# A change to a kernel

A Trainium2 kernel in raw Bass. Each change is traced through the code before it is run; then its result is given, and at the end why.

## The inputs

From the reference program:

~~~python
kernel_name = 'mk_xattn_ffn_d1_seqx_r8_53b102'
~~~

The reference program's inputs, by name, type and shape:

~~~text
x: float32 [32, 64, 512]
ctx_4096: float32 [32, 64, 512]
L0_xattn_Wq: float32 [512, 64]
L0_xattn_Wk: float32 [512, 64]
L0_xattn_Wv: float32 [512, 64]
L0_xattn_Wo: float32 [64, 512]
L0_xattn_bo: float32 [64]
L0_xattn_g: float32 [1, 64, 1]
L0_ffn_gamma: float32 [512]
L0_ffn_beta: float32 [512]
L0_ffn_w1: float32 [512, 512]
L0_ffn_b1: float32 [512]
L0_ffn_w3: float32 [512, 512]
L0_ffn_b3: float32 [512]
~~~

## The kernel

This version passes the check below. Parts that the changes do not touch are left out, as marked.

~~~python
from contextlib import ExitStack
import concourse.bass as bass
from concourse import mybir
F32 = mybir.dt.float32
F32R = mybir.dt.float32r
BF16 = mybir.dt.bfloat16
U32 = mybir.dt.uint32
I32 = mybir.dt.int32
ALU = mybir.AluOpType
ACT = mybir.ActivationFunctionType
AX = mybir.AxisListType.X
P = 128
EPS = 1e-5
QMAX = 127.0
MAGIC = 12582912.0
RSQRT_SEED = float(0x5F3759DF)
CONST_P = ["ident", "ident1", "hsel", "hsel1", "hsel2", "M0", "M0a", "M0b", "M1", "M1a", "M1b", "A0", "A1", "cT0", "cT1",
           "cA0", "cA1", "cA2", "cA3"]
CONST_V = ["r0", "r1", "r2", "r3", "identb", "magic", "neg_magic",
           "q_hi", "q_hi2", "q_lo", "q_sel", "k_hi", "k_hi2", "k_lo0", "k_lo1", "woT", "A_even", "A_odd"]
PREP_V = ["bn", "aggr"]
PREP_A = ["ctx_hi", "qn", "q_hi"]
PREP_P = ["ctx_lo", "q_lo"]
RES_V = ["x1", "bn", "aggr", "x1g"]
RSQRT_V = ["w_norm", "w_res", "w_prep", "shift", "seed"] + [f"{s}{i}" for i in range(3) for s in ("sq", "half", "y")] + ["nmr"]
Z_V = ["zb", "amax", "s", "inv"]
MM1_V = ["u", "ub"]
MM2_V = ["amax", "s", "inv", "f"]
MM1_A = ["quant", "hT"]
MM2_A = ["gelu", "quant", "hT"]
MM_T = ["hT", "mm"]
FW_V = ["amax0", "amax1", "amax2", "amax3", "s", "inv"]
FW_T = ["T0", "T1", "T2", "T3", "scale"]
S3_V = ["rz", "m0", "m1"]
S4_P = [f"{s}{i}" for i in range(2) for s in ("t1_", "t2_", "t3_", "y_")]
def lin(t, a, c):
    if isinstance(t, int) and t == 0:
        return c
    assert c >= 0
    return t * a + c
def of_group(t, g, per, n):
    return lin(t, 2 * per, g * per + n)
def of_batch(t, b, per, n):
    return lin(t, 4 * per, b * per + n)
def of_pair(t, g, per, n):
    return lin(t, per, (g // 2) * per + n)
def wait(eng, sem, value):
    if isinstance(value, int) and value <= 0:
        return
    eng.wait_ge(sem, value)
def held(eng, value):
    return value if isinstance(value, int) else eng.compute_val(value)
def xattn_ffn_kernel(nc, x, ctx, Wq, Wk, Wv, Wo, bo, g, gamma, beta, w1, b1, w3, b3, out):
    NB, C, N = x.shape
    HID = Wq.shape[0]
    H = HID // C
    NG = NB // 2
    NJ = N // P
    NP = HID // P
    FO = w1.shape[0] // P
    assert 2 * C == P and N == 512 and HID == 512 and FO == NJ
    GUARD = 64
    KQ, KK = GUARD + H, GUARD + 1
    S1_BANK = (0, 0, 1, 0, 1, 1, 0, 1)
    MW = P + 2
    with ExitStack() as es:
        def sb(name, shape, dt=F32):
            return es.enter_context(nc.sbuf_tensor(name, shape, dt))
        def ps(name, shape=(P, 512)):
            return es.enter_context(nc.psum_tensor(name, list(shape), F32))
        def sem(name):
            return es.enter_context(nc.semaphore(name))
        xg = x.rearrange("(g b) c n -> g (b c) n", b=2)
        cg = ctx.rearrange("(g b) c n -> g (b c) n", b=2)
        og = out.rearrange("(g b) c n -> g (b c) n", b=2)
        ident, identb = sb("ident", [P, P]), sb("identb", [P, P], BF16)
        hsel = sb("hsel", [P, HID])
        wraw = sb("wraw", [P, 3, NP, C])
        wo_raw = sb("wo_raw", [C, HID])
        woT = sb("woT", [P, NP, C])
        wqS, wkS = sb("wqS", [P, HID], F32R), sb("wkS", [P, HID], F32R)
        wqA = sb("wqA", [KQ, HID], F32R)
        wkA = [sb(f"wkA{i}", [KK, HID], F32R) for i in range(2)]
        Aext = sb("Aext", [KK, H, C + 1])
        boB, g8 = sb("boB", [P, C]), sb("g8", [P, 1])
        gammaB, betaB = sb("gammaB", [P, N]), sb("betaB", [P, N])
        b1B, b3B = sb("b1B", [P, N]), sb("b3B", [P, N])
        magic = sb("magic", [P, 2])
        fw_am, fw_s, fw_inv = (sb(name, [P, 2, FO]) for name in ("fw_am", "fw_s", "fw_inv"))
        wT = [sb(f"wT{i}", [P, NJ, N], BF16) for i in range(2)]
        swB = [sb(f"swB{i}", [P, N]) for i in range(2)]
        xin, cin = [sb(f"xin{i}", [P, N]) for i in range(2)], [sb(f"cin{i}", [P, N]) for i in range(2)]
        qn = sb("qn", [P, N])
        q_hi, q_lo = sb("q_hi", [P, N], F32R), sb("q_lo", [P, N], F32R)
        c_hi, c_lo = sb("c_hi", [P, N], F32R), sb("c_lo", [P, N], F32R)
        qS, cS = [sb(f"qS{i}", [P, N], F32R) for i in range(4)], [sb(f"cS{i}", [P, N], F32R) for i in range(4)]
# ... lines 97 to 100 left out
        FFN_COL, PREP_COL = 8, 9
# ... lines 102 to 108 left out
        V = [sb(f"V{i}", [P, 2, H, C]) for i in range(2)]
        fw_raw = [e[:, :, :] for e in Eq[2:4]]
        t1, t2, t3 = sb("t1", [P, 2, 4, C]), sb("t2", [P, 2, 2, C]), sb("t3", [P, 2, C])
        Y = [sb(f"Y{i}", [P, NJ, 2, C]) for i in range(2)]
# ... lines 113 to 124 left out
        A = [ps(f"A{i}") for i in range(2)]
        B = [ps(f"B{i}") for i in range(2)]
        U = [ps(f"U{i}") for i in range(2)]
        Gb = ps("Gb")
        X = ps("X")
        ld_attn, ld_ffn, ld_w = sem("ld_attn"), sem("ld_ffn"), [sem("ld_w1"), sem("ld_w3")]
        const_pool, const_t, const_v = sem("const_pool"), sem("const_t"), sem("const_v")
        fw_v, fw_q, fw_a, fw_t = sem("fw_v"), sem("fw_q"), sem("fw_a"), sem("fw_t")
        x_in, c_in = [sem(f"x_in{i}") for i in range(2)], [sem(f"c_in{i}") for i in range(2)]
        xr_in = [sem(f"xr_in{i}") for i in range(2)]
        stored = [sem(f"stored{i}") for i in range(2)]
# ... lines 136 to 148 left out
        def group_at(t, gr, steps, name):
            return of_group(t, gr, len(steps), steps.index(name) + 1)
        def batch_at(t, b, steps, name):
            return of_batch(t, b, len(steps), steps.index(name) + 1)
        def rsqrt_at(t, k, name):
            return group_at(t, k + 2, RSQRT_V, name)
        LOOP = 6
        RAMP_IN, RAMP_OUT = range(0, LOOP), range(NG - 2, NG + 5)
        TURNS = (NG - 2 - LOOP) // 2
        def whole(eng, iteration):
            for k in RAMP_IN:
                iteration(0, k)
            with eng.Fori(0, TURNS) as t:
                iteration(t, LOOP)
                iteration(t, LOOP + 1)
            for k in RAMP_OUT:
                iteration(0, k)
        def straight(t):
            return isinstance(t, int)
        def is_group(t, gr):
            return not straight(t) or 0 <= gr < NG
        def is_batch(t, b):
            return not straight(t) or 0 <= b < NB
        def last_group(t, gr):
            return straight(t) and gr == NG - 1
        def own_bank(t, gr):
            return straight(t) and gr >= NG - 3
        def ffn_bank(t, gr, i):
            return A[1 - i] if own_bank(t, gr) else X
        block = es.enter_context(nc.Block())
        @block.sync
        def _(sp):
            def attention_constants():
                for i, w in enumerate((Wq, Wk, Wv)):
                    sp.dma_start(wraw[:, i], w.rearrange("(p q) c -> q p c", q=P)).then_inc(ld_attn, 16)
                sp.dma_start(wo_raw[:, :], Wo).then_inc(ld_attn, 16)
            def ffn_constants():
                sp.dma_start(boB[:, :], bo.rearrange("(a c) -> a c", a=1).broadcast_to((P, C))).then_inc(ld_ffn, 16)
                for h in range(2):
                    sp.dma_start(g8[h * C:(h + 1) * C, :], g[0]).then_inc(ld_ffn, 16)
                for dst, src in ((gammaB, gamma), (betaB, beta), (b1B, b1), (b3B, b3)):
                    sp.dma_start(dst[:, :], src.rearrange("(a n) -> a n", a=1).broadcast_to((P, N))).then_inc(ld_ffn, 16)
            def iteration(t, k):
                if k >= 0 and is_group(t, k + 2):
                    wait(sp, prep_a, group_at(t, k, PREP_A, "q_hi"))
                    sp.dma_start(xin[k % 2][:, :], xg[lin(t, 2, k + 2)]).then_inc(x_in[k % 2], 16)
                if is_group(t, k - 2):
                    wait(sp, res_v, group_at(t, k - 4, RES_V, "x1"))
                    sp.dma_start(xr[k % 2][:, :], xg[lin(t, 2, k - 2)]).then_inc(xr_in[k % 2], 16)
                if is_group(t, k + 1):
                    gr = k + 1
                    moves = (("ctx_lo", c_hi, c_lo, cS, cA, c_moved), ("q_lo", q_hi, q_lo, qS, qA, q_moved))
                    split = {m[0]: held(sp, group_at(t, gr, PREP_P, m[0])) for m in moves}
                    used = [held(sp, of_batch(t, 2 * gr - 4 + h, 8, 8)) for h in range(2)]
                    for step, hi, lo, stack, aux, moved in moves:
                        wait(sp, prep_p, split[step])
                        for h in range(2):
                            wait(sp, s2_logits, used[h])
                            buf, rows = (2 * gr + h) % 4, slice(h * C, (h + 1) * C)
                            for dst, src in ((stack[buf][0:C, :], hi), (stack[buf][C:P, :], lo), (aux[buf][0:C, :], hi)):
                                sp.dma_start(dst.bitcast(F32), src[rows, :].bitcast(F32)).then_inc(moved[gr % 2], 16)
                if is_group(t, k - 5):
                    wait(sp, out_p, of_group(t, k - 5, 1, 1))
                    sp.dma_start(og[lin(t, 2, k - 5)], fo[(k - 5) % 2][:, :]).then_inc(stored[(k - 5) % 2], 16)
                if k >= 0 and is_group(t, k + 2):
                    transposed, split = held(sp, of_group(t, k, 1, 1)), held(sp, group_at(t, k, PREP_P, "ctx_lo"))
                    wait(sp, ctxT_t, transposed)
                    wait(sp, prep_p, split)
                    sp.dma_start(cin[k % 2][:, :], cg[lin(t, 2, k + 2)]).then_inc(c_in[k % 2], 16)
            for gr in range(2):
                sp.dma_start(xin[gr][:, :], xg[gr]).then_inc(x_in[gr], 16)
                sp.dma_start(cin[gr][:, :], cg[gr]).then_inc(c_in[gr], 16)
                if gr == 0:
                    attention_constants()
            for i, w in enumerate((w1, w3)):
                sp.dma_start(fw_raw[i], w.rearrange("(p q) n -> q p n", q=P)).then_inc(ld_w[i], 16)
            iteration(0, -1)
            ffn_constants()
            whole(sp, iteration)
            for s in stored:
                sp.wait_ge(s, 16 + 16 * NG // 2)
        @block.gpsimd
        def _(pool):
            pool.memset(ident[:, :], 0.0).then_inc(const_pool, 1)
            pool.wait_ge(const_pool, 1)
            pool.affine_select(out=ident[:, :], in_=ident[:, :], compare_op=ALU.not_equal, fill=1.0, base=0,
                               pattern=[[-1, P]], channel_multiplier=1).then_inc(const_pool, 1)
            pool.memset(hsel[:, :], 1.0).then_inc(const_pool, 1)
            pool.wait_ge(const_pool, 3)
            pool.affine_select(out=hsel[:, :], in_=hsel[:, :], compare_op=ALU.is_ge, fill=0.0, base=C * GUARD,
                               pattern=[[1, HID]], channel_multiplier=-C).then_inc(const_pool, 1)
            pool.wait_ge(const_pool, 4)
            pool.affine_select(out=hsel[:, :], in_=hsel[:, :], compare_op=ALU.is_ge, fill=0.0, base=C - 1 - C * GUARD,
                               pattern=[[-1, HID]], channel_multiplier=C).then_inc(const_pool, 1)
            def ended(name):
                pool.wait_ge(const_pool, CONST_P.index(name) + 1)
            for i in range(2):
                ended(("hsel2", "M0b")[i])
                pool.memset(Mblk[i][:, :, :], 0.0).then_inc(const_pool, 1)
                ended(f"M{i}")
                pool.memset(Mblk[i][0:C, :, P:P + 1], 1.0).then_inc(const_pool, 1)
# ... lines 250 to 264 left out
            def prep(t, gr):
                pool.wait_ge(prep_a, group_at(t, gr, PREP_A, "ctx_hi"))
                wait(pool, c_moved[(gr - 1) % 2], of_pair(t, gr - 1, 96, 96))
                pool.tensor_tensor(c_lo[:, :], cin[gr % 2][:, :], c_hi[:, :].bitcast(F32), ALU.subtract).then_inc(prep_p, 1)
                pool.wait_ge(prep_a, group_at(t, gr, PREP_A, "q_hi"))
                wait(pool, q_moved[(gr - 1) % 2], of_pair(t, gr - 1, 96, 96))
                pool.tensor_tensor(q_lo[:, :], qn[:, :], q_hi[:, :].bitcast(F32), ALU.subtract).then_inc(prep_p, 1)
            def heads(t, b, hf):
                v, gr = V[hf], b // 2
                def at(name):
                    return batch_at(t, b, S4_P, f"{name}_{hf}")
# ... lines 276 to 286 left out
            def residual(t, gr):
                pool.wait_ge(res_v, group_at(t, gr, RES_V, "x1"))
                wait(pool, out_p, of_group(t, gr - 2, 1, 1))
                pool.tensor_tensor(x1b[gr % 2][:, :], x1[:, :], b3B[:, :], ALU.add).then_inc(x1b_p, 1)
            def normalise(t, gr):
                pool.wait_ge(rsqrt_v, rsqrt_at(t, gr + 2, "y2"))
                wait(pool, yT_t, of_group(t, gr - 1, 1, 1))
                pool.tensor_tensor(yn[:, :, :], Y[gr % 2][:, :, :, :].rearrange("p j b c -> p (j b) c"),
                                   ry[:, 0:8].rearrange("p (a b) -> p a b", b=1).broadcast_to((P, 8, C)),
                                   ALU.mult).then_inc(yn_p, 1)
            def iteration(t, k):
                if straight(t) and k == 1:
                    pool.wait_ge(ld_ffn, 16 * 7)
                if is_group(t, k - 3):
                    normalise(t, k - 3)
                if is_batch(t, 2 * k - 4):
                    heads(t, 2 * k - 4, 1)
                if is_group(t, k + 1):
                    prep(t, k + 1)
                if is_group(t, k - 5):
                    gf = k - 5
                    pool.wait_ge(mm2_v, group_at(t, gf, MM2_V, "f"))
                    wait(pool, stored[gf % 2], of_pair(t, gf, 16, 16))
                    pool.tensor_tensor(fo[gf % 2][:, :], f[:, :], x1b[gf % 2][:, :], ALU.add).then_inc(out_p, 1)
                if is_batch(t, 2 * k - 3):
                    heads(t, 2 * k - 3, 0)
                if is_group(t, k - 3):
                    residual(t, k - 3)
                if is_batch(t, 2 * k - 3):
                    heads(t, 2 * k - 3, 1)
                if is_batch(t, 2 * k - 2):
                    heads(t, 2 * k - 2, 0)
            iteration(0, -2)
            iteration(0, -1)
            whole(pool, iteration)
        @block.scalar
        def _(act):
            def k_row(t, b):
                act.wait_ge(krow_ready, of_batch(t, b, 1, 1))
                wait(act, s2_logits, of_batch(t, b - 2, 8, 4))
                act.activation(wkA[b % 2][GUARD:KK, :], A[0][GUARD:KK, :], ACT.Copy).then_inc(krow_copied, 1)
            def q_rows(t, b):
                act.wait_ge(qrow_ready, of_batch(t, b, 1, 1))
                wait(act, s2_logits, of_batch(t, b - 4, 8, 8))
                act.activation(qA[b % 4][GUARD:KQ, :], A[1][GUARD:KQ, :], ACT.Copy).then_inc(qrow_copied, 1)
            def exp(t, b, n):
                dst = Ek[b % 2][:, n, :] if n < 4 else Eq[b % 4][:, n - 4, :]
                act.wait_ge(s2_logits, of_batch(t, b, 8, n + 1))
                if n == 0:
                    wait(act, gt_ready, of_batch(t, b - 2, 1, 1))
                if n == 4:
                    wait(act, u_ready, of_batch(t, b - 4, 8, 8))
                act.activation(dst, B[n % 2][:, :], ACT.Exp).then_inc(s2_exp, 1)
            def quantise(i, src, done):
                act.activation(qz[:, i, :], src, ACT.Identity, bias=magic[:, 0:1], scale=inv[:, i:i + 1]).then_inc(done, 1)
            def transposed(i, bank, done):
                act.activation(hT[:, i].rearrange("p j r -> p (j r)"), bank[:, :], ACT.Identity,
                               bias=magic[:, 1:2]).then_inc(done, 1)
            def ffn_weight_rows(i, p):
                if p == 0:
                    act.wait_ge(const_v, CONST_V.index("magic") + 1)
                    act.wait_ge(fw_v, (i + 1) * len(FW_V))
                act.activation(fw_raw[i][:, p, :], fw_raw[i][:, p, :], ACT.Identity, bias=magic[:, 0:1],
                               scale=fw_inv[:, i, p:p + 1]).then_inc(fw_q, 1)
            def ffn_weight_part(i, c):
                step = i * len(FW_T) + c + 1
                bank = U[(step - 1) % 2]
                act.wait_ge(fw_t, step)
                if c < NJ:
                    act.activation(wT[i][:, c, :], bank[:, :], ACT.Identity, bias=magic[:, 1:2]).then_inc(fw_a, 1)
                else:
                    act.activation(swB[i][:, :], bank[:, :], ACT.Copy).then_inc(fw_a, 1)
            def quantise_z(t, gr):
                act.wait_ge(z_v, group_at(t, gr, Z_V, "inv"))
                quantise(0, zb[:, :], mm1_a)
            def transposed_z(t, gr):
                act.wait_ge(mm1_t, group_at(t, gr, MM_T, "hT"))
                transposed(0, ffn_bank(t, gr, 0), mm1_a)
            def gelu(t, gr):
                act.wait_ge(mm1_v, group_at(t, gr, MM1_V, "ub"))
                act.activation(h2[:, :], ub[:, :], ACT.Gelu).then_inc(mm2_a, 1)
            def even_slot(t, k, n):
# ... lines 369 to 374 left out
                if n == 1 and is_group(t, gp):
                    act.wait_ge(c_in[gp % 2], of_pair(t, gp, 16, 16))
                    wait(act, c_moved[(gp - 1) % 2], of_pair(t, gp - 1, 96, 96))
                    act.activation(c_hi[:, :], cin[gp % 2][:, :], ACT.Copy).then_inc(prep_a, 1)
                if n == 2 and is_group(t, g2) and not last_group(t, g2):
                    quantise_z(t, g2)
                if n == 3 and is_group(t, gp):
                    act.wait_ge(rsqrt_v, rsqrt_at(t, gp - 2, "nmr"))
                    wait(act, prep_p, group_at(t, gp - 1, PREP_P, "q_lo"))
                    act.activation(qn[:, :], xin[gp % 2][:, :], ACT.Identity, bias=nmr[:, 0:1],
                                   scale=ry[:, PREP_COL:PREP_COL + 1]).then_inc(prep_a, 1)
                if n == 4 and is_group(t, gp):
                    wait(act, q_moved[(gp - 1) % 2], of_pair(t, gp - 1, 96, 96))
                    act.activation(q_hi[:, :], xin[gp % 2][:, :], ACT.Identity, bias=nmr[:, 0:1],
                                   scale=ry[:, PREP_COL:PREP_COL + 1]).then_inc(prep_a, 1)
                if n == 5 and is_group(t, g2) and not last_group(t, g2):
# ... lines 391 to 403 left out
                if n == 3 and is_group(t, g2) and not last_group(t, g2):
                    gelu(t, g2)
                if n == 0 and last_group(t, g2 + 1):
                    quantise_z(t, g2 + 1)
                if n == 2 and last_group(t, g2 + 1):
                    transposed_z(t, g2 + 1)
                if n == 6 and is_group(t, g2):
                    act.wait_ge(mm2_v, group_at(t, g2, MM2_V, "inv"))
                    quantise(1, h2[:, :], mm2_a)
            def iteration(t, k):
                for h, extras in ((0, even_slot), (1, odd_slot)):
                    b1_, b2_, b3_ = (2 * k + h - d for d in range(3))
                    for n in range(8):
                        if n == 5 and is_batch(t, b1_):
                            k_row(t, b1_)
                        if is_batch(t, b2_):
                            exp(t, b2_, n)
                            if n == 0:
                                q_rows(t, b2_)
                        if n == 2 and is_batch(t, b3_):
                            act.wait_ge(gt_ready, of_batch(t, b3_, 1, 1))
                            wait(act, m_ready, of_batch(t, b3_ - 1, 1, 1))
                            act.activation(GTs[:, :], Gb[0:KK, :], ACT.Copy).then_inc(gt_copied, 1)
                        extras(t, k, n)
                        if straight(t) and 2 * k + h in (0, 1) and n >= 4:
                            ffn_weight_rows(h, n - 4)
                        if straight(t) and 2 * k + h in (1, 2) and n >= 3:
                            ffn_weight_part(2 * k + h - 1, n - 3)
            iteration(0, -2)
            iteration(0, -1)
            whole(act, iteration)
        @block.vector
        def _(dve):
            def const(name, ins):
                ins.then_inc(const_v, 1)
            def ffn_weight_max(i, p):
                if p == 0:
                    dve.wait_ge(ld_w[i], 16)
                dve.tensor_reduce(fw_am[:, i, p:p + 1], fw_raw[i][:, p, :], AX, ALU.max,
                                  apply_absolute_value=True).then_inc(fw_v, 1)
            def ffn_weight_scales(i):
                base = i * len(FW_V)
                dve.wait_ge(fw_v, base + FO)
                dve.tensor_scalar(fw_s[:, i, :], fw_am[:, i, :], 1.0 / QMAX, 1e-8, ALU.mult, ALU.max).then_inc(fw_v, 1)
                dve.wait_ge(fw_v, base + FO + 1)
                dve.reciprocal(fw_inv[:, i, :], fw_s[:, i, :]).then_inc(fw_v, 1)
            def constants():
                dve.wait_ge(const_pool, CONST_P.index("hsel2") + 1)
                const("identb", dve.tensor_copy(identb[:, :], ident[:, :]))
                const("magic", dve.memset(magic[:, 0:1], MAGIC))
                const("neg_magic", dve.memset(magic[:, 1:2], -MAGIC))
                for i, (S, lows) in enumerate(((wqS, [wqA]), (wkS, wkA))):
                    dve.wait_ge(const_t, i + 1)
                    const("hi", dve.tensor_copy(S[0:C, :], A[i][0:C, :]))
                    const("hi2", dve.tensor_copy(S[C:P, :], A[i][0:C, :]))
                    dve.wait_ge(const_v, CONST_V.index("q_hi" if i == 0 else "k_hi") + 1)
                    for lo in lows:
                        const("lo", dve.tensor_tensor(lo[0:C, :], A[i][0:C, :], S[0:C, :].bitcast(F32), ALU.subtract))
                    if i == 0:
                        const("q_sel", dve.tensor_copy(wqA[GUARD:KQ, :], hsel[GUARD:KQ, :]))
                dve.wait_ge(const_t, 3)
                const("woT", dve.tensor_copy(woT[:, :, :], B[0][:, 0:NP * C].rearrange("p (q c) -> p q c", q=NP)))
                for p in range(FO):
                    ffn_weight_max(0, p)
                ffn_weight_scales(0)
                dve.wait_ge(const_t, 4)
                dve.wait_ge(const_pool, len(CONST_P))
                for i in range(2):
                    const("A_h", dve.tensor_scalar(Aext[0:C, i::2, 0:C], U[i][0:C, 0:NP * C].rearrange("p (q c) -> p q c", q=NP),
                                                   float(C) ** -0.5, None, ALU.mult))
            def rsqrt(t, k, *names):
                for name in names:
                    if not name.startswith("w_"):
                        dve.wait_ge(rsqrt_v, rsqrt_at(t, k, RSQRT_V[RSQRT_V.index(name) - 1]))
                    if name == "w_norm":
                        if is_group(t, k - 2):
                            dve.wait_ge(norm_v, of_group(t, k - 2, 1, 1))
                        ins = dve.tensor_scalar(rw[:, 0:8], n2[:, :], 1e-24, None, ALU.max)
                    elif name == "w_res":
                        if is_group(t, k - 3):
                            dve.wait_ge(res_v, group_at(t, k - 3, RES_V, "aggr"))
                        ins = dve.tensor_scalar(rw[:, FFN_COL:FFN_COL + 1], fmv[:, 1:2], 1.0 + EPS, EPS * EPS,
                                                ALU.mult, ALU.add)
                    elif name == "w_prep":
                        if is_group(t, k + 2):
                            dve.wait_ge(prep_v, group_at(t, k + 2, PREP_V, "aggr"))
                        ins = dve.tensor_scalar(rw[:, PREP_COL:PREP_COL + 1], pmv[:, 1:2], EPS, None, ALU.add)
                    elif name == "shift":
                        if is_group(t, k + 1):
                            wait(dve, prep_a, group_at(t, k + 1, PREP_A, "q_hi"))
                        if is_group(t, k - 3):
                            dve.wait_ge(yn_p, of_group(t, k - 3, 1, 1))
                        ins = dve.tensor_scalar(ry[:, :].bitcast(U32), rw[:, :].bitcast(U32), 1, None,
                                                ALU.logical_shift_right)
                    elif name == "seed":
                        ins = dve.tensor_scalar(ry[:, :].bitcast(I32), ry[:, :].bitcast(I32), -1.0, RSQRT_SEED,
                                                ALU.mult, ALU.add)
                    elif name.startswith("sq"):
                        ins = dve.tensor_tensor(rt[:, :], ry[:, :], ry[:, :], ALU.mult)
                    elif name.startswith("half"):
                        ins = dve.scalar_tensor_tensor(rt[:, :], rt[:, :], -0.5, rw[:, :], ALU.mult, ALU.mult)
                    elif name.startswith("y"):
                        ins = dve.scalar_tensor_tensor(ry[:, :], rt[:, :], 1.5, ry[:, :], ALU.add, ALU.mult)
                    else:
                        ins = dve.scalar_tensor_tensor(nmr[:, :], pmv[:, 0:1], -1.0, ry[:, PREP_COL:PREP_COL + 1],
                                                       ALU.mult, ALU.mult)
                    ins.then_inc(rsqrt_v, 1)
            def maximum(t, b, n):
                bank = A[S1_BANK[n]]
                dve.wait_ge(s1_logits, of_batch(t, b, 8, n + 1))
                if n < 4:
                    if n == 0:
                        wait(dve, krow_ready, of_batch(t, b - 2, 1, 1))
                    dve.tensor_reduce(nmk[b % 2][:, n:n + 1], bank[:, :], AX, ALU.max, negate=True).then_inc(s1_max, 1)
                else:
                    if n == 4:
                        wait(dve, qrow_ready, of_batch(t, b - 2, 1, 1))
                    dve.tensor_reduce(nmq[b % 2][:, n - 4, :], bank[:, :].rearrange("p (h d) -> p h d", h=H), AX,
                                      ALU.max, negate=True).then_inc(s1_max, 1)
            def m_normalise(t, b):
                dve.wait_ge(m_ready, of_batch(t, b, 1, 1))
                wait(dve, s3_v, batch_at(t, b - 1, S3_V, "m1"))
                m = Gb[:, 0:NP * (C + 1)].rearrange("p (q c) -> p q c", q=NP)
                dve.reciprocal(rz[:, :], m[:, :, C]).then_inc(s3_v, 1)
                dve.wait_ge(s3_v, batch_at(t, b, S3_V, "rz"))
                wait(dve, u_ready, of_batch(t, b - 2, 8, 8))
                for h in range(2):
                    rows = slice(h * C, (h + 1) * C)
                    dve.tensor_tensor(Mblk[b % 2][rows, :, rows], m[rows, :, 0:C],
                                      rz[rows, :].rearrange("p (q a) -> p q a", a=1).broadcast_to((C, NP, C)),
                                      ALU.mult).then_inc(s3_v, 1)
            def sums_inverse(t, b, n):
                uu = U[n % 2][:, 0:2 * MW].rearrange("p (q c) -> p q c", q=2)
                dve.wait_ge(u_ready, of_batch(t, b, 8, n + 1))
                dve.reciprocal(rs[n % 2][:, :, :], uu[:, :, P:MW]).then_inc(u_recip, 1)
            def divide(t, b, n):
                j, pp = n // 2, n % 2
                uu = U[pp][:, 0:2 * MW].rearrange("p (q c) -> p q c", q=2)
                dve.wait_ge(u_recip, of_batch(t, b, 8, n + 1))
                if n % 4 == 0:
                    wait(dve, s4_p, batch_at(t, b - 1, S4_P, f"t1_{j // 2}"))
                dve.tensor_tensor(V[j // 2][:, j % 2, 4 * pp:4 * pp + 4, :].rearrange("p (q h) c -> p q h c", q=2),
                                  uu[:, :, 0:P].rearrange("p q (h c) -> p q h c", h=2),
                                  rs[pp][:, :, :].rearrange("p q (h a) -> p q h a", a=1).broadcast_to((P, 2, 2, C)),
                                  ALU.mult).then_inc(u_used, 1)
            def ffn_row_scale(done, at, i, src, *names):
                for name in names:
# ... lines 551 to 554 left out
                    elif name == "s":
                        dve.wait_ge(done, at("amax"))
                        ins = dve.tensor_scalar(sc[:, i:i + 1], am[:, i:i + 1], 1.0 / QMAX, 1e-8, ALU.mult, ALU.max)
                    else:
                        dve.wait_ge(done, at("s"))
                        ins = dve.reciprocal(inv[:, i:i + 1], sc[:, i:i + 1])
                    ins.then_inc(done, 1)
            def ffn_product(i, bank, dst, done):
                dve.scalar_tensor_tensor(dst, bank[:, :], sc[:, i:i + 1], swB[i][:, :], ALU.mult, ALU.mult).then_inc(done, 1)
            def ffn_z(t, gr):
                dve.wait_ge(rsqrt_v, rsqrt_at(t, gr + 3, "y2"))
                dve.wait_ge(res_v, group_at(t, gr, RES_V, "x1g"))
                wait(dve, mm1_a, group_at(t, gr - 1, MM1_A, "quant"))
                dve.scalar_tensor_tensor(zb[:, :], x1g[:, :], ry[:, FFN_COL:FFN_COL + 1], betaB[:, :], ALU.mult,
                                         ALU.add).then_inc(z_v, 1)
            def ffn_product1(t, gr):
                dve.wait_ge(mm1_t, group_at(t, gr, MM_T, "mm"))
                wait(dve, mm2_a, group_at(t, gr - 1, MM2_A, "quant"))
                ffn_product(0, ffn_bank(t, gr, 0), u[:, :], mm1_v)
            def ffn_bias1(t, gr):
                dve.wait_ge(mm1_v, group_at(t, gr, MM1_V, "u"))
                dve.tensor_tensor(ub[:, :], u[:, :], b1B[:, :], ALU.add).then_inc(mm1_v, 1)
            def even_slot(t, k, n, place):
                g1, g2, g3 = k - 3, k - 4, k - 5
                def at1(name):
                    return group_at(t, g1, RES_V, name)
                def at2(name):
                    return group_at(t, g2, Z_V, name)
# ... lines 583 to 593 left out
                if last_group(t, g1) and (n, place) == (6, 2):
                    rsqrt(t, k, *RSQRT_V)
                if (n, place) == (1, 2) and is_group(t, g3):
                    dve.wait_ge(mm2_t, group_at(t, g3, MM_T, "mm"))
# ... lines 598 to 617 left out
            def odd_slot(t, k, n, place):
                g0, g2, gp = k - 2, k - 4, k + 2
                def at2(name):
                    return group_at(t, g2, MM2_V, name)
                if is_group(t, gp):
                    if (n, place) == (0, 2):
                        dve.wait_ge(x_in[gp % 2], of_pair(t, gp, 16, 16))
                        dve.bn_stats(pst[:, :], xin[gp % 2][:, :]).then_inc(prep_v, 1)
                    if (n, place) == (1, 1):
                        dve.wait_ge(prep_v, group_at(t, gp, PREP_V, "bn"))
# ... lines 628 to 639 left out
                if last_group(t, g2 + 1):
                    if (n, place) == (0, 2):
                        ffn_z(t, g2 + 1)
                        for name in Z_V[1:]:
                            ffn_row_scale(z_v, lambda step: group_at(t, g2 + 1, Z_V, step), 0, zb[:, :], name)
                    if (n, place) == (6, 2):
                        ffn_product1(t, g2 + 1)
                        ffn_bias1(t, g2 + 1)
                if (n, place) == (4, 1) and is_group(t, g0):
                    dve.wait_ge(square_a, of_group(t, g0, 1, 1))
                    dve.tensor_reduce(n2[:, :], sq[:, :, :], AX, ALU.add).then_inc(norm_v, 1)
                if not straight(t) or k == -2 or 0 <= k < NG + 2:
                    rsqrt(t, k, *{(4, 2): ("w_norm", "w_res", "w_prep"), (5, 0): ("shift",), (5, 1): ("seed",), (5, 2): ("sq0",),
                                  (6, 0): ("half0",), (6, 1): ("y0",), (6, 2): ("sq1",), (7, 0): ("half1",), (7, 1): ("y1",),
                                  (7, 2): ("sq2", "half2", "y2", "nmr")}.get((n, place), ()))
            def iteration(t, k):
                for h, extras in ((0, even_slot), (1, odd_slot)):
                    b1_, b3_, b4_ = (2 * k + h - d for d in (0, 2, 3))
                    for n in range(8):
                        late = n in (1, 5, 6)
                        if not late and is_batch(t, b1_):
                            maximum(t, b1_, n)
                        if n == 4 and is_batch(t, b3_):
                            m_normalise(t, b3_)
                        extras(t, k, n, 0)
                        if is_batch(t, b4_):
                            sums_inverse(t, b4_, n)
                        extras(t, k, n, 1)
                        if is_batch(t, b4_):
                            divide(t, b4_, n)
                        if late and is_batch(t, b1_):
                            maximum(t, b1_, n)
                        extras(t, k, n, 2)
                        if straight(t) and k == 0 and h == 0:
                            if n < 4:
                                rsqrt(t, -1, *RSQRT_V[4 * n:4 * n + 4])
                            else:
                                ffn_weight_max(1, n - 4)
                        if straight(t) and k == 0 and h == 1 and n == 0:
                            ffn_weight_scales(1)
                if straight(t) and k == 0:
                    dve.wait_ge(ld_ffn, 16 * 7)
                    dve.tensor_scalar(g8[:, :], g8[:, :], float(C) ** 0.5, None, ALU.mult).then_inc(const_v, 1)
                    dve.wait_ge(const_v, len(CONST_V) + 1)
            for i, cols in enumerate((rw, pmv, fmv, n2)):
                const(f"r{i}", dve.memset(cols[:, :], 1.0))
            dve.wait_ge(const_v, 4)
            iteration(0, -2)
            constants()
            iteration(0, -1)
            whole(dve, iteration)
        @block.tensor
        def _(pe):
            pe.wait_ge(ld_attn, 16 * 4)
            pe.wait_ge(const_pool, 2)
            for i in range(2):
                for p in range(NP):
                    last = pe.transpose(A[i][0:C, p * P:(p + 1) * P], wraw[:, i, p, :], ident[:, :])
                last.then_inc(const_t, 1)
            for p in range(NP):
                last = pe.transpose(B[0][:, p * C:(p + 1) * C], wo_raw[:, p * P:(p + 1) * P], ident[0:C, 0:C])
            last.then_inc(const_t, 1)
            pe.wait_ge(const_v, CONST_V.index("woT") + 1)
            for h in range(2):
                rows = slice(h * C, (h + 1) * C)
                for p in range(NP):
                    last = pe.matmul(U[h][0:C, p * C:(p + 1) * C], wraw[rows, 2, p, :], woT[rows, p, :],
                                     start=True, stop=True)
            last.then_inc(const_t, 1)
            pe.wait_ge(const_v, CONST_V.index("k_lo1") + 1)
            pe.wait_ge(const_pool, len(CONST_P))
            def guard_logits(t, b, n):
                s, cols, gr = b % 4, slice(n % 4 * P, (n % 4 + 1) * P), b // 2
                if n == 0:
                    wait(pe, s1_max, of_batch(t, b - 1, 8, 7))
                elif n == 2:
                    wait(pe, qrow_copied, of_batch(t, b - 1, 1, 1))
                elif n == 6:
                    pe.wait_ge(krow_copied, of_batch(t, b, 1, 1))
                else:
                    pe.wait_ge(s1_max, of_batch(t, b, 8, {1: 1, 3: 2, 4: 3, 5: 5, 7: 6}[n]))
                if b % 2 == 0 and n % 4 == 0:
                    moved = (c_moved, q_moved)[n // 4]
                    pe.wait_ge(moved[gr % 2], of_pair(t, gr, 96, 96))
                lhsT, rhs = (wkS[:, cols], cS[s][:, :]) if n < 4 else (qS[s][:, cols], wqS[:, :])
                pe.matmul(A[S1_BANK[n]][:, :], lhsT, rhs, start=True, stop=True).then_inc(s1_logits, 1)
            def k_row(t, b):
                pe.wait_ge(s1_max, of_batch(t, b, 8, 4))
                for p in range(NP):
                    last = pe.matmul(A[0][GUARD:KK, p * P:(p + 1) * P], nmk[b % 2][:, p:p + 1], identb[:, :],
                                     start=True, stop=True)
                last.then_inc(krow_ready, 1)
            def q_rows(t, b):
                pe.wait_ge(s1_max, of_batch(t, b, 8, 8))
                for j in range(NJ):
                    last = pe.matmul(A[1][GUARD:KQ, j * P:(j + 1) * P], nmq[b % 2][:, j, :], identb[:, :],
                                     start=True, stop=True)
                last.then_inc(qrow_ready, 1)
            def logits(t, b, n):
                s, cols = b % 4, slice(n % 4 * P, (n % 4 + 1) * P)
# ... lines 740 to 743 left out
                if n < 4:
                    pe.matmul(bank, cS[s][:, cols], wkS[:, :], start=True, stop=False)
                    last = pe.matmul(bank, cA[s][:, cols], wkA[b % 2][:, :], start=False, stop=True)
                else:
                    pe.matmul(bank, wqS[:, cols], qS[s][:, :], start=True, stop=False)
                    last = pe.matmul(bank, wqA[:, cols], qA[s][:, :], start=False, stop=True)
                last.then_inc(s2_logits, 1)
            def kv(t, b, j):
                gr = b // 2
                if j == 0:
                    wait(pe, s3_v, batch_at(t, b - 1, S3_V, "m1"))
                    pe.wait_ge(ctxT_a, of_group(t, gr, 1, 1))
                pe.wait_ge(s2_exp, of_batch(t, b, 8, j + 1))
                last = pe.matmul(Gb[0:KK, :], cT[gr % 2][:, j, b % 2, :], Ek[b % 2][:, j, :], start=j == 0, stop=j == NJ - 1)
                if j == NJ - 1:
                    last.then_inc(gt_ready, 1)
            def m_rows(t, b):
                pe.wait_ge(gt_copied, of_batch(t, b, 1, 1))
                for h in range(H):
                    lo, col = h % 2 * C, h // 2 * (C + 1)
                    last = pe.matmul(Gb[lo:lo + C, col:col + C + 1], GTs[:, h * C:(h + 1) * C], Aext[:, h, :],
                                     start=True, stop=True)
                last.then_inc(m_ready, 1)
            def attend(t, b, n):
                j, pp = n // 2, n % 2
                if n == 0:
                    if straight(t) and b == 0:
                        pe.wait_ge(fw_a, 2 * len(FW_T))
                    pe.wait_ge(s3_v, batch_at(t, b, S3_V, "m1"))
                    pe.wait_ge(s2_exp, of_batch(t, b, 8, 8))
                wait(pe, u_used, of_batch(t, b, 8, n - 1))
                for q in range(2):
                    last = pe.matmul(U[pp][:, q * MW:(q + 1) * MW], Eq[b % 4][:, 2 * pp + q, j * P:(j + 1) * P],
                                     Mblk[b % 2][:, 2 * pp + q, :], start=True, stop=True)
                last.then_inc(u_ready, 1)
            def ffn_transpose(i, bank, done):
                for c in range(NJ):
                    last = pe.transpose(bank[:, c * P:(c + 1) * P], qz[:, i, c * P:(c + 1) * P], ident[:, :])
                last.then_inc(done, 1)
            def ffn_matmul(i, bank, done):
                for c in range(NJ):
                    last = pe.matmul(bank[:, :], hT[:, i, c, :], wT[i][:, c, :], start=c == 0, stop=c == NJ - 1)
                last.then_inc(done, 1)
            def ffn_weight_part(i, c):
                step = i * len(FW_T) + c
                bank = U[step % 2]
                if step == 0:
                    pe.wait_ge(const_v, len(CONST_V))
                wait(pe, fw_a, step - 1)
                if c < NJ:
                    pe.wait_ge(fw_q, (i + 1) * FO)
                    for p in range(FO):
                        last = pe.transpose(bank[:, p * P:(p + 1) * P], fw_raw[i][:, p, c * P:(c + 1) * P], ident[:, :])
                else:
                    for p in range(FO):
                        last = pe.matmul(bank[:, p * P:(p + 1) * P], fw_s[:, i, p:p + 1].broadcast_to((P, P)), ident[:, :],
                                         start=True, stop=True)
                last.then_inc(fw_t, 1)
            def even_slot(t, k, n):
                g1, g2, g3 = k - 3, k - 4, k - 5
# ... lines 804 to 806 left out
                if n == 2 and is_group(t, g1):
                    if own_bank(t, g3):
                        pe.wait_ge(res_v, group_at(t, g1 - 1, RES_V, "x1"))
                    elif is_group(t, g3):
                        pe.wait_ge(mm2_v, group_at(t, g3, MM2_V, "f"))
                    else:
                        pe.wait_ge(ctxT_a, of_group(t, k - 1, 1, 1))
                    pe.wait_ge(yn_p, of_group(t, g1, 1, 1))
                    for j in range(NJ):
                        last = pe.transpose(X[:, j * P:(j + 1) * P], yn[:, 2 * j:2 * j + 2, :].rearrange("p b c -> p (b c)"),
                                            ident[:, :])
                    last.then_inc(yT_t, 1)
                if n == 4 and is_group(t, g2) and not last_group(t, g2):
                    if own_bank(t, g2 - 1):
# ... lines 821 to 828 left out
            def odd_slot(t, k, n):
                g2 = k - 4
                if n == 0 and is_group(t, k):
                    pe.wait_ge(c_in[k % 2], of_pair(t, k, 16, 16))
                    if is_group(t, k - 4):
                        pe.wait_ge(mm1_v, group_at(t, k - 4, MM1_V, "u"))
                    elif k == 3:
                        pe.wait_ge(res_v, group_at(t, k - 3, RES_V, "x1"))
                    else:
                        wait(pe, ctxT_a, of_group(t, k - 1, 1, 1))
                    for j in range(NJ):
                        last = pe.transpose(X[:, j * P:(j + 1) * P], cin[k % 2][:, j * P:(j + 1) * P], ident[:, :])
                    last.then_inc(ctxT_t, 1)
                if last_group(t, g2 + 1):
                    if n == 1:
# ... lines 844 to 849 left out
                if n == 7 and is_group(t, g2):
# ... lines 851 to 857 left out
                    ffn_transpose(1, ffn_bank(t, g2, 1), mm2_t)
            def iteration(t, k):
                for h, extras in ((0, even_slot), (1, odd_slot)):
                    b1_, b2_, b3_, b4_ = (2 * k + h - d for d in range(4))
                    for n in range(8):
                        late = n in (1, 5, 6)
                        if not late and is_batch(t, b1_):
                            guard_logits(t, b1_, n)
                        if n == 4 and is_batch(t, b3_):
                            m_rows(t, b3_)
                        if is_batch(t, b4_):
                            attend(t, b4_, n)
                        if is_batch(t, b2_):
                            logits(t, b2_, n)
                        if late and is_batch(t, b1_):
                            guard_logits(t, b1_, n)
                        if n == 0 and is_batch(t, b2_):
                            q_rows(t, b2_)
                        if n == 4 and is_batch(t, b1_):
                            k_row(t, b1_)
                        if n in (0, 2) and is_batch(t, b3_):
                            kv(t, b3_, 2 + n // 2)
                        if n in (5, 7) and is_batch(t, b2_):
                            kv(t, b2_, n // 2 - 2)
                        extras(t, k, n)
                        if straight(t) and 2 * k + h in (1, 2) and 2 <= n < 2 + len(FW_T):
                            ffn_weight_part(2 * k + h - 1, n - 2)
            iteration(0, -2)
            iteration(0, -1)
            whole(pe, iteration)
_INS = ["x", "ctx_4096", "L0_xattn_Wq", "L0_xattn_Wk", "L0_xattn_Wv", "L0_xattn_Wo", "L0_xattn_bo", "L0_xattn_g",
        "L0_ffn_gamma", "L0_ffn_beta", "L0_ffn_w1", "L0_ffn_b1", "L0_ffn_w3", "L0_ffn_b3"]
def kernel(**inputs):
# ... lines 891 to 895 left out
    for name in _INS:
        a = _np.ascontiguousarray(inputs[name])
        arrays[f"in_{name}"] = a
        args.append(nc.dram_tensor(f"in_{name}", a.shape, mybir.dt.from_np(a.dtype), kind="ExternalInput").ap())
    shape = arrays["in_x"].shape
    args.append(nc.dram_tensor("out_0", shape, F32, kind="ExternalOutput").ap())
# ... lines 902 to 905 left out
~~~

## The check

Each version is built for the chip and then run in the instruction-level simulator with its race detector on. The run must end, and the outputs must be finite and agree with the reference within bounds. A version can fail by a data race, a semaphore race, a deadlock, NaN or inf, wrong values, a read of memory that it has not written, or a refusal by the build. The simulator fills memory that was never written with NaN and refuses most reads of bytes that still belong to an earlier tile. The race detector takes semaphore waits and drains, with what follows from them, as order. Queue order serves between TensorE's matmuls and transposes, except in the row-tile case below; on another engine it does not order a compute instruction's write after an earlier compute instruction's read, whatever the distance. It also counts as data races, when nothing orders them, two engines on one PSUM bank and 32-partition quadrant, reads included; two matmuls from different row tiles of one tiling mode into one bank and quadrant; and two Pool instructions in which different Q7 cores both read or both write the same 16 partitions, the cores being counted from each operand's start partition. A wait on an engine's compute instruction covers its earlier compute instructions. Most reads of SBUF or PSUM bytes last written under another tensor's name are refused, padding included.

## Change 1, to the kernel above

~~~diff
--- before.py
+++ after.py
@@ -17,7 +17,7 @@
 CONST_P = ["ident", "ident1", "hsel", "hsel1", "hsel2", "M0", "M0a", "M0b", "M1", "M1a", "M1b", "A0", "A1", "cT0", "cT1",
            "cA0", "cA1", "cA2", "cA3"]
 CONST_V = ["r0", "r1", "r2", "r3", "identb", "magic", "neg_magic",
-           "q_hi", "q_hi2", "q_lo", "q_sel", "k_hi", "k_hi2", "k_lo0", "k_lo1", "woT", "A_even", "A_odd"]
+           "k_hi", "k_hi2", "k_lo0", "k_lo1", "q_hi", "q_hi2", "q_lo", "q_sel", "woT", "A_even", "A_odd"]
 PREP_V = ["bn", "aggr"]
 PREP_A = ["ctx_hi", "qn", "q_hi"]
 PREP_P = ["ctx_lo", "q_lo"]
@@ -188,6 +188,9 @@
                     sp.dma_start(g8[h * C:(h + 1) * C, :], g[0]).then_inc(ld_ffn, 16)
                 for dst, src in ((gammaB, gamma), (betaB, beta), (b1B, b1), (b3B, b3)):
                     sp.dma_start(dst[:, :], src.rearrange("(a n) -> a n", a=1).broadcast_to((P, N))).then_inc(ld_ffn, 16)
+            def first_loads(gr):
+                sp.dma_start(xin[gr][:, :], xg[gr]).then_inc(x_in[gr], 16)
+                sp.dma_start(cin[gr][:, :], cg[gr]).then_inc(c_in[gr], 16)
             def iteration(t, k):
                 if k >= 0 and is_group(t, k + 2):
                     wait(sp, prep_a, group_at(t, k, PREP_A, "q_hi"))
@@ -207,6 +210,8 @@
                             buf, rows = (2 * gr + h) % 4, slice(h * C, (h + 1) * C)
                             for dst, src in ((stack[buf][0:C, :], hi), (stack[buf][C:P, :], lo), (aux[buf][0:C, :], hi)):
                                 sp.dma_start(dst.bitcast(F32), src[rows, :].bitcast(F32)).then_inc(moved[gr % 2], 16)
+                        if k == -1 and step == "ctx_lo":
+                            first_loads(1)
                 if is_group(t, k - 5):
                     wait(sp, out_p, of_group(t, k - 5, 1, 1))
                     sp.dma_start(og[lin(t, 2, k - 5)], fo[(k - 5) % 2][:, :]).then_inc(stored[(k - 5) % 2], 16)
@@ -215,14 +220,11 @@
                     wait(sp, ctxT_t, transposed)
                     wait(sp, prep_p, split)
                     sp.dma_start(cin[k % 2][:, :], cg[lin(t, 2, k + 2)]).then_inc(c_in[k % 2], 16)
-            for gr in range(2):
-                sp.dma_start(xin[gr][:, :], xg[gr]).then_inc(x_in[gr], 16)
-                sp.dma_start(cin[gr][:, :], cg[gr]).then_inc(c_in[gr], 16)
-                if gr == 0:
-                    attention_constants()
+            first_loads(0)
+            attention_constants()
+            iteration(0, -1)
             for i, w in enumerate((w1, w3)):
                 sp.dma_start(fw_raw[i], w.rearrange("(p q) n -> q p n", q=P)).then_inc(ld_w[i], 16)
-            iteration(0, -1)
             ffn_constants()
             whole(sp, iteration)
             for s in stored:
@@ -425,8 +427,8 @@
                             wait(act, m_ready, of_batch(t, b3_ - 1, 1, 1))
                             act.activation(GTs[:, :], Gb[0:KK, :], ACT.Copy).then_inc(gt_copied, 1)
                         extras(t, k, n)
-                        if straight(t) and 2 * k + h in (0, 1) and n >= 4:
-                            ffn_weight_rows(h, n - 4)
+                        if straight(t) and 2 * k + h == 1:
+                            ffn_weight_rows(n // 4, n % 4)
                         if straight(t) and 2 * k + h in (1, 2) and n >= 3:
                             ffn_weight_part(2 * k + h - 1, n - 3)
             iteration(0, -2)
@@ -452,20 +454,17 @@
                 const("identb", dve.tensor_copy(identb[:, :], ident[:, :]))
                 const("magic", dve.memset(magic[:, 0:1], MAGIC))
                 const("neg_magic", dve.memset(magic[:, 1:2], -MAGIC))
-                for i, (S, lows) in enumerate(((wqS, [wqA]), (wkS, wkA))):
+                for i, (S, lows) in enumerate(((wkS, wkA), (wqS, [wqA]))):
                     dve.wait_ge(const_t, i + 1)
                     const("hi", dve.tensor_copy(S[0:C, :], A[i][0:C, :]))
                     const("hi2", dve.tensor_copy(S[C:P, :], A[i][0:C, :]))
-                    dve.wait_ge(const_v, CONST_V.index("q_hi" if i == 0 else "k_hi") + 1)
+                    dve.wait_ge(const_v, CONST_V.index("k_hi" if i == 0 else "q_hi") + 1)
                     for lo in lows:
                         const("lo", dve.tensor_tensor(lo[0:C, :], A[i][0:C, :], S[0:C, :].bitcast(F32), ALU.subtract))
-                    if i == 0:
+                    if i == 1:
                         const("q_sel", dve.tensor_copy(wqA[GUARD:KQ, :], hsel[GUARD:KQ, :]))
                 dve.wait_ge(const_t, 3)
                 const("woT", dve.tensor_copy(woT[:, :, :], B[0][:, 0:NP * C].rearrange("p (q c) -> p q c", q=NP)))
-                for p in range(FO):
-                    ffn_weight_max(0, p)
-                ffn_weight_scales(0)
                 dve.wait_ge(const_t, 4)
                 dve.wait_ge(const_pool, len(CONST_P))
                 for i in range(2):
@@ -670,13 +669,12 @@
                         if late and is_batch(t, b1_):
                             maximum(t, b1_, n)
                         extras(t, k, n, 2)
-                        if straight(t) and k == 0 and h == 0:
-                            if n < 4:
-                                rsqrt(t, -1, *RSQRT_V[4 * n:4 * n + 4])
-                            else:
-                                ffn_weight_max(1, n - 4)
-                        if straight(t) and k == 0 and h == 1 and n == 0:
-                            ffn_weight_scales(1)
+                        if straight(t) and k == 0 and h == 0 and n < 4:
+                            rsqrt(t, -1, *RSQRT_V[4 * n:4 * n + 4])
+                        if straight(t) and k == 0 and n // 4 != h:
+                            ffn_weight_max(h, n % 4)
+                        if straight(t) and k == 0 and n == (7, 3)[h]:
+                            ffn_weight_scales(h)
                 if straight(t) and k == 0:
                     dve.wait_ge(ld_ffn, 16 * 7)
                     dve.tensor_scalar(g8[:, :], g8[:, :], float(C) ** 0.5, None, ALU.mult).then_inc(const_v, 1)
@@ -694,7 +692,7 @@
             pe.wait_ge(const_pool, 2)
             for i in range(2):
                 for p in range(NP):
-                    last = pe.transpose(A[i][0:C, p * P:(p + 1) * P], wraw[:, i, p, :], ident[:, :])
+                    last = pe.transpose(A[i][0:C, p * P:(p + 1) * P], wraw[:, 1 - i, p, :], ident[:, :])
                 last.then_inc(const_t, 1)
             for p in range(NP):
                 last = pe.transpose(B[0][:, p * C:(p + 1) * C], wo_raw[:, p * P:(p + 1) * P], ident[0:C, 0:C])
@@ -706,7 +704,7 @@
                     last = pe.matmul(U[h][0:C, p * C:(p + 1) * C], wraw[rows, 2, p, :], woT[rows, p, :],
                                      start=True, stop=True)
             last.then_inc(const_t, 1)
-            pe.wait_ge(const_v, CONST_V.index("k_lo1") + 1)
+            pe.wait_ge(const_v, CONST_V.index("q_sel") + 1)
             pe.wait_ge(const_pool, len(CONST_P))
             def guard_logits(t, b, n):
                 s, cols, gr = b % 4, slice(n % 4 * P, (n % 4 + 1) * P), b // 2
~~~

### Trace

**Step 1, the hunks in order.**
- `CONST_V`: the four `k_*` names move before the four `q_*` names. Length stays 18.
- SP: `first_loads(gr)` is defined (xin, cin, `x_in`, `c_in`). It is called for group 1 inside `iteration(0, -1)` after the `ctx_lo` moves.
- SP start: group 0, attention constants, `iteration(0, -1)`, then the `fw_raw` loads (`ld_w`).
- ACT: `ffn_weight_rows` now runs only in turn 2k+h = 1, all eight slots, as `(n // 4, n % 4)`. It touches `fw_raw`, `fw_q` and waits on `fw_v`.
- DVE constants: `wkS` comes from A[0] and `wqS` from A[1]. The first weight max and scales leave `constants()`.
- DVE k = 0: max and scales of weight 0 in h = 0, slots 4 to 7, and of weight 1 in h = 1, slots 0 to 3 (`fw_v`, `fw_am`, `fw_s`, `fw_inv`).
- PE: the transpose source becomes `wraw[:, 1 - i]`; the final constant wait names `q_sel`.

**Step 2, constants order.** Is each S filled from its own weight? `wraw` index 0 is Wq and index 1 is Wk. PE puts index 1 in A[0] at `const_t` 1 and index 0 in A[1] at `const_t` 2. DVE i = 0 takes `(wkS, wkA)` from A[0], and i = 1 takes `(wqS, [wqA])` from A[1]. The data match.

The counts: r0..r3 give 1..4, identb 5, magic 6, neg_magic 7, k_hi 8, k_hi2 9, k_lo0 10, k_lo1 11, q_hi 12, q_hi2 13, q_lo 14, q_sel 15, woT 16, A_even 17, A_odd 18. The issue order on DVE is hi, hi2, lo0, lo1, then hi, hi2, lo, q_sel, which agrees. The waits 8 and 12 each come before the `lo` that reads S[0:C]. PE waits for 15 before guard logits overwrite A[0] and A[1], and its earlier `woT` wait of 16 already covers that.

**Step 3, SP order at the start.** Can `iteration(0, -1)` on SP block on something loaded later? With k = -1 only the group 0 moves run, apart from `first_loads(1)`. They wait for `prep_p` 1 and 2. `prep_p` 1 follows `ctx_hi` of group 0, which reads cin[0], loaded first. `prep_p` 2 follows `q_hi`, which needs the rsqrt of k = -2 over xin[0], also loaded first.

DVE at k = -1 waits `x_in[1]` in `odd_slot`. That load is issued after `prep_p` 1, which needs only `ctx_hi` from ACT and Pool's subtract. The printed lines show no wait from those back to DVE's k = -1 statistics. The rsqrt for group 0 is finished in DVE's k = -2 iteration. No cycle appears here.

The `fw_raw` loads are now issued after `prep_p` 2, and DVE first reads `fw_raw` at k = 0, h = 0, n = 4 behind `dve.wait_ge(ld_w[i], 16)`. That order holds.

**Step 4, DVE weight counts.** For k = 0, `n // 4 != h` gives h = 0: n = 4..7 and h = 1: n = 0..3. In slot 7 of h = 0, max(0, 3) is followed by `ffn_weight_scales(0)`, so `fw_v` goes 1..4, 5, 6. In h = 1, max(1, 0..3) gives 7..10 and scales(1) at n = 3 gives 11, 12. The bases 0 and 6 agree with the waits 4, 5 and 10, 11. ACT's waits on `fw_v` are 6 for weight 0 and 12 for weight 1, so ACT overwrites `fw_raw[i]` only after DVE has read it.

**Step 5, who raises `fw_q` and when.** Only `ffn_weight_rows` increments it. Before the change, weight 0's four rows ran in turn 0, slots 4 to 7, and PE needed them in turn 1. Now, in turn 2k+h = 1 (k = 0, h = 1), ACT issues:
- slot 0: exp(0, 0), q_rows(0), rows(0, 0), `fw_q` 1
- slot 1: exp(0, 1), rows(0, 1), `fw_q` 2
- slot 2: exp(0, 2), rows(0, 2), `fw_q` 3
- slot 3: exp(0, 3), then rows(0, 3), `fw_q` 4

In that turn `b2_` is 2k + h - 1 = 0, and `is_batch(0, 0)` holds, so `exp` is really issued first in each of these slots.

**Step 6, who waits for `fw_q`.** In PE's turn 1 the line `2 <= n < 2 + len(FW_T)` calls `ffn_weight_part(0, 0)` at the end of slot 2. With c = 0 it executes `pe.wait_ge(fw_q, (i + 1) * FO)`, and FO = NJ = 512 / 128 = 4, so the wait is for 4. Its other waits are `const_v` 18, met by `constants()`, and `fw_a` -1, skipped.

Is row 3 reachable while PE stands there? ACT slot 3 begins with `act.wait_ge(s2_logits, of_batch(t, b, 8, n + 1))`. For t = 0, b = 0, n = 3 this is 0 * 8 + 4 = 4.

**Step 7, the count of `s2_logits`.** PE's `logits(t, b2_, n)` adds one per slot, and b2_ = 0 first occurs in this same turn. Slots 0, 1 and 2 give 3. The fourth increment comes from `logits(0, 3)` in slot 3, which is after `ffn_weight_part(0, 0)` in PE's stream. No earlier turn issues logits, since b2_ would be negative.

So PE holds at `fw_q` >= 4 with the value at most 3, and ACT holds at `s2_logits` >= 4 with the value at most 3. A wait stops its own engine's stream, so neither later increment is ever issued. Timing does not alter this.

The hidden lines 740 to 743 of `logits` sit before the matmuls; the one printed increment of `s2_logits` follows them. The hidden parts of the slot functions are not needed for the cycle.

**Step 8, remaining places.** PE part(1, 0) in turn 2 waits for `fw_q` 8, which ACT would finish in turn 1 slot 7, so that pair alone would be sound. Eq[2], which is `fw_raw[0]`, is overwritten by exp of batch 2 in turn 3, after ACT's `fw_t` waits in turn 1. Could a race be met before the hang? The moved reads and writes of `fw_raw` are closed by `ld_w`, `fw_v` and `fw_q`, and the A banks by `const_t` and `const_v`.

**Step 9, forecast.** The cycle between PE in slot 2 and ACT in slot 3 of turn 1 is certain on every schedule, and nothing earlier in the printed changes races or reads unwritten bytes. The run is expected to stop with PE waiting on `fw_q` and ACT on `s2_logits`.

Verdict before the run: it deadlocks (chance of passing: 2 in 100).

### Result

The version deadlocked.

~~~text
DeadlockException: Deadlock detected!
simulate(): machine quiescent with 41 timeline(s) still parked — deadlock:
  core 0 I-105: parked on SemWait { wait: SyncWait { sync_type: semaphore, id: 125, ant_name: Some("prep_p"), wait_mode: sem_ge_imm, wait_value: Some(5), wait_reg: None }, receive_overhead_ns: 0 }
  core 0 I-1093: parked on SemWait { wait: SyncWait { sync_type: semaphore, id: 134, ant_name: Some("s2_logits"), wait_mode: sem_ge_imm, wait_value: Some(4), wait_reg: None }, receive_overhead_ns: 8 }
  core 0 I-2137: parked on SemWait { wait: SyncWait { sync_type: semaphore, id: 128, ant_name: Some("s1_logits"), wait_mode: sem_ge_imm, wait_value: Some(12), wait_reg: None }, receive_overhead_ns: 7 }
[cut]
~~~

## Trying a fix

Steps 5 to 7 found it: I-1093, `s2_logits` 4, is ACT at `exp(0, 3)`; PE's `fw_q` 4 wait falls in the cut part. The moved rows line set it off. PE's parts must start a slot later, after `logits(0, 3)`; this keeps the new row pacing.

~~~diff
--- before.py
+++ after.py
@@ -879,6 +879,6 @@
                             kv(t, b2_, n // 2 - 2)
                         extras(t, k, n)
-                        if straight(t) and 2 * k + h in (1, 2) and 2 <= n < 2 + len(FW_T):
-                            ffn_weight_part(2 * k + h - 1, n - 2)
+                        if straight(t) and 2 * k + h in (1, 2) and 3 <= n < 3 + len(FW_T):
+                            ffn_weight_part(2 * k + h - 1, n - 3)
             iteration(0, -2)
             iteration(0, -1)
~~~

PE now issues `logits(0, 3)` before waiting for `fw_q` 4, so ACT can finish row 3 and then take `fw_t` 1 in the same slot. Five parts fit slots 3 to 7. `fw_v` 12 needs only PE's slot 3 guard logits, before the part. The U banks stay closed by `fw_a` 10 before `attend`. The remaining risk is a fault in left-out lines or behind the hang. Chance of passing: 88 in 100.

The patched version passed the check.

The run confirms that the cycle is gone; the patched version was not run on a chip. The patch cures the fault, and gives up one slot of TensorE's lead in both turns. "must start a slot later" is too strong: issuing weight 0's rows by ScalarE's slot 2 would also do, and turn 2's parts did not need the shift, since ScalarE issues all eight rows in turn 1. "needs only PE's slot 3 guard logits" omits `dve.wait_ge(ld_w[i], 16)`.

## Why change 1 failed

A wait holds back every later instruction of its own engine, as the code's single streams show. Before the change, weight 0's rows were issued in turn 0, a turn ahead of the consumer's wait, so TensorE's slot 2 was safe. The Trainium skill's page "Debugging Trainium Hangs" names unsatisfiable semaphore waits as a cause of hangs, so a chip would hang too (not run).

The trace in hindsight. Steps 5 to 7 decided it, and the run bears them out. Step 7 named the left-out lines of `logits` without relying on them; the parked wait fits its count. Step 3's question about the moved first loads, and step 8's about the reuse of `fw_raw`, are settled for the simulator by the patched version, which keeps those lines. It also keeps the `fw_q` 8 wait of step 8, now issued in slot 3 of turn 2.

To carry over. When work on one engine is moved to a later slot of a software-pipelined schedule, or a consumer's wait is moved to an earlier one, compare the slot of the increment that completes the waited count with the slot of that wait. Then check whether the producer must first pass a wait that only the consumer's later instructions can meet, directly or through other engines.
